# A change to a kernel

A Trainium2 kernel in raw Bass. Each change is traced through the code before it is run; then its result is given, and at the end why.

## The inputs

The reference program's inputs, by name, type and shape:

~~~text
x: float32 [6250, 64]
src: int32 [200000]
dst: int32 [200000]
edge_attr_16: float32 [200000, 16]
edge_weight: float32 [200000]
edge_weight_n2: float32 [200000]
L0_gnn_W1n: float32 [64, 128]
L0_gnn_b1n: float32 [128]
L0_gnn_W1r: float32 [64, 128]
L0_gnn_Wl1: float32 [64, 128]
L0_gnn_bl1: float32 [128]
L0_gnn_W2n: float32 [128, 64]
L0_gnn_b2n: float32 [64]
L0_gnn_W2r: float32 [128, 64]
L0_gnn_Wl2: float32 [128, 64]
L0_gnn_bl2: float32 [64]
L2_gnn_W: float32 [64, 64]
L2_gnn_b: float32 [64]
L2_gnn_deg_coeff: float32 [2]
L2_gnn_coeff_param: float32 [3]
L2_gnn_scale_param: float32 [1]
L3_gnn_W: float32 [64, 64]
L3_gnn_w_att: float32 [1, 144]
L3_gnn_bias: float32 [64]
~~~

## The kernel

This version passes the check below. Parts that the changes do not touch are left out, as marked.

~~~python
from contextlib import ExitStack
import numpy as np
import concourse.bass as bass
from concourse import mybir
F32 = mybir.dt.float32
I32 = mybir.dt.int32
I16 = mybir.dt.int16
BF16 = mybir.dt.bfloat16
ALU = mybir.AluOpType
ACT = mybir.ActivationFunctionType
AX = mybir.AxisListType.X
P = 128
N = 6250
E = 200000
D = 64
NB = 49
NP = P * NB
LASTN = N - (NB - 1) * P
C = 1563
LASTE = E - (P - 1) * C
EP = P * C
ZROW = EP
K = 48
W = 66
NT = 4
TR = NP + P
# ... lines 27 to 32 stand in the diff
FORCE = 0.5
class Queue:
    def __init__(self, sem):
        self.sem, self.count, self.items = sem, 0, []
    def op(self, make, *tokens):
        self.count += 1
        self.items.append((make, tokens, self.sem, 1))
        return self.sem, self.count
    def raw(self, make, *tokens):
        self.items.append((make, tokens, None, 0))
    def dma(self, make, slot, *tokens):
        slot[1] += 16
        self.items.append((make, tokens, slot[0], 16))
        return slot[0], slot[1]
# ... lines 47 to 56 left out
class Section:
    def __init__(self, name, sem):
        self.name, self.new, self.slots = name, sem, []
        self.sp, self.act, self.pool, self.pe, self.dve = (Queue(sem(f"{name}_{n}")) for n in ("sp", "act", "pool", "pe", "dve"))
        self.all = (self.sp, self.act, self.pool, self.pe, self.dve)
    def slot(self, name):
        self.slots.append([self.new(f"{self.name}_{name}"), 0])
        return self.slots[-1]
# ... lines 65 to 74 left out
def gnn_kernel(nc, x, src, dst, eattr, ew, ew2, W1n, b1n, W1r, Wl1, bl1, W2n, b2n, W2r, Wl2, bl2,
               W2g, b2g, dcoef, cpar, spar, W3, watt, bias3, out):
    with ExitStack() as ctx:
# ... lines 78 to 81 left out
        def dram(name, shape, dt=F32):
            return nc.dram_tensor(name, shape, dt, kind="Internal").ap()
# ... lines 84 to 86 left out
        AXD = dram("AXD", (EP + NP, 1))
        T2 = dram("T2", (NP, D))
        T3 = dram("T3", (NP, D))
        T4 = dram("T4", (NP, W))
        T5 = dram("T5", (NP, W))
        SRT = dram("SRT", (C, P), I16)
# ... lines 93 to 100 stand in the diff
            if start is not None:
                uoff[0] = start
            uoff[0] += n
            assert uoff[0] <= 22000
            return U[:, uoff[0] - n:uoff[0]]
        srci = sb("srci", [P, C], I32)
        dsti = sb("dsti", [P, C], I32)
        dstf = sb("dstf", [P, C])
        cont = sb("cont", [P, C])
        base = sb("base", [P, C])
        ea = sb("ea", [P, C])
        E3 = sb("E3", [P, NC, BF])
        X = sb("X", [P, NB, D])
        A = sb("A", [P, NB, W])
        T = sb("T", [P, NB, W])
        ident = sb("ident", [P, P])
# ... lines 117 to 119 left out
        iotaf = sb("iotaf", [P, P])
        iotab = sb("iotab", [P, P], BF16)
        iotap = sb("iotap", [P, 1])
        WmT = sb("WmT", [P, P])
        Wp = sb("Wp", [P, P])
        Wst = sb("Wst", [P, P])
        W2c = sb("W2c", [P, P])
        wtmp = sb("wtmp", [P, P])
        bias1 = sb("bias1", [P, 2])
        bias1s = sb("bias1s", [P, 1])
        brow = sb("brow", [P, 3, D])
# ... lines 131 to 133 left out
        sc = sb("sc", [P, 48])
        deg = sb("deg", [P, NB])
        rdeg = sb("rdeg", [P, NB])
        dis = sb("dis", [P, NB])
        nod = sb("nod", [P, 8, NB])
# ... lines 139 to 142 left out
        flag = sb("flag", [1, 4], I32)
        carry = sb("carry", [P, 2, W])
        inc = sb("inc", [P, W])
        edge = sb("edge", [P, 8, NB])
        idx2 = sb("idx2", [P, 2, K], I32)
        catT = sb("catT", [P, 2, P])
        hT = sb("hT", [P, 2, P])
        small = sb("small", [P, P])
        small2 = sb("small2", [P, P])
        trf = sb("trf", [P, 1])
        spare = sb("spare", [P, NB])
        onesf = sb("onesf", [P, P])
        ps = [ctx.enter_context(nc.psum_tensor(f"ps{i}", [P, 512], F32)) for i in range(8)]
# ... lines 156 to 162 stand in the diff
            return [v for v in t if v]
        def node_rows(dr):
            return dr.rearrange("(b p) f -> p b f", p=P)
        def scan_block(dve, ring, b, i, width, d0, init, tok, d0tok=()):
            k0, n = BLOCKS[b]
# ... lines 168 to 172 left out
        def layernorm(S, *tok):
            act, dve = S.act, S.dve
            l1 = dve.op(lambda e: e.tensor_reduce(nod[:, 0, :], X[:, :, :], AX, ALU.add), *tok)
            l2 = dve.op(lambda e: e.tensor_scalar(nod[:, 0, :], nod[:, 0, :], 1.0 / D, None, ALU.mult), l1)
            l3 = dve.op(lambda e: e.tensor_tensor(X[:, :, :], X[:, :, :], bc(nod[:, 0, :].unsqueeze(2), g3), ALU.subtract), l2)
            l4 = dve.op(lambda e: e.tensor_tensor(T[:, :, 0:D], X[:, :, :], X[:, :, :], ALU.mult), l3)
            l5 = dve.op(lambda e: e.tensor_reduce(nod[:, 1, :], T[:, :, 0:D], AX, ALU.add), l4)
            l6 = dve.op(lambda e: e.tensor_scalar(nod[:, 1, :], nod[:, 1, :], 1.0 / D, 1e-5, ALU.mult, ALU.add), l5)
# ... lines 181 to 186 stand in the diff
            for b in range(NB):
                i = b % 2
                c3 = pe.op(lambda e, b=b, i=i: e.transpose(ps[i][0:D, 0:P], X[:, b, :], ident[:, :]), f0[i])
                f0[i] = c4 = act.op(lambda e, i=i: e.activation(catT[0:D, i, :], ps[i][0:D, 0:P], ACT.Copy), c3, f1[i])
                f1[i] = c5 = pe.op(lambda e, i=i: e.matmul(ps[2 + i][:, 0:D], catT[0:D, i, :], wt[:, :], start=True, stop=True), c4, f2[i])
                f2[i] = evac(b, ps[2 + i][:, 0:D], c5)
            return f2[(NB - 1) % 2]
        def sage(S, Rres, done, busy):
            act, pe, dve = S.act, S.pe, S.dve
            cat = [small, small2]
            f = {(n, i): [done, *busy] for n in ("cat", "p0", "catT", "p2", "hT", "p6") for i in range(2)}
            for b in range(NB):
                i = b % 2
                c1 = dve.op(lambda e, b=b, i=i: e.tensor_copy(cat[i][:, 0:D], A[:, b, 0:D]), *f["cat", i])
                c2 = dve.op(lambda e, b=b, i=i: e.tensor_copy(cat[i][:, D:P], X[:, b, :]))
                c3 = pe.op(lambda e, i=i: e.transpose(ps[i][:, 0:P], cat[i][:, :], ident[:, :]), c2, *f["p0", i])
                f["cat", i] = [c3]
                c4 = dve.op(lambda e, i=i: e.tensor_copy(catT[:, i, :], ps[i][:, 0:P]), c3, *f["catT", i])
                f["p0", i] = [c4]
                c5 = pe.op(lambda e, i=i: e.matmul(ps[2 + i][:, 0:P], Wst[:, :], catT[:, i, :], start=True, stop=True), c4, *f["p2", i])
                f["catT", i] = [c5]
                c6 = act.op(lambda e, i=i: e.activation(hT[:, i, :], ps[2 + i][:, 0:P], ACT.Relu, bias=bias1s[:, :]), c5, *f["hT", i])
                f["p2", i] = [c6]
                c7 = pe.op(lambda e, i=i: e.matmul(ps[6 + i][:, 0:P], hT[:, i, :], W2c[:, :], start=True, stop=True), c6, *f["p6", i])
                f["hT", i] = [c7]
                dve.op(lambda e, b=b, i=i: e.tensor_copy(T[:, b, 0:D], ps[6 + i][:, 0:D]), c7)
                c9 = dve.op(lambda e, b=b, i=i: e.tensor_tensor(Rres[:, b, :], ps[6 + i][:, D:P], brow[:, 0, :], ALU.add), c7)
                f["p6", i] = [c9]
            return c9
        def head(S):
# ... lines 217 to 228 left out
            load_edges(sp, dsti[:, :], dst, t_dpad)
            Wt1, Wt2 = Aflat[:, 0:C], Tflat[:, 0:C]
            load_edges(sp, Wt1, ew, t_z1)
            t_ld = load_edges(sp, Wt2, ew2, t_z2)
            sp.dma(lambda e: e.dma_start(X[:, 0:NB - 1, :], node_rows(x[0:(NB - 1) * P, :])), s_ldx)
# ... lines 234 to 239 stand in the diff
            lw(Wst[0:D, :], W1n)
            lw(Wst[D:P, :], W1r)
            lw(wtmp[D:P, :], Wl1)
            lw(W2c[:, 0:D], W2n)
            lw(W2c[:, D:P], W2r)
# ... lines 245 to 263 left out
            pool.op(lambda e: e.iota(spare[:, :], pattern=[[P, NB]], base=EP, channel_multiplier=1, **imp))
            pool.op(lambda e: e.iota(trf[:, :], pattern=[[0, 1]], base=NP, channel_multiplier=1, **imp))
            for m, cmp, fill, cm, st, o in ((ident, ALU.not_equal, 1.0, 1, -1, o0), (trilo, ALU.is_gt, 0.0, 1, -1, o1),
                                            (triup, ALU.is_gt, 0.0, -1, 1, o2), (triin, ALU.is_ge, 0.0, -1, 1, o4)):
                t_cst = pool.op(lambda e, m=m, cmp=cmp, fill=fill, cm=cm, st=st: e.affine_select(
# ... lines 269 to 274 stand in the diff
            t_slot0 = act.dma(lambda e: e.dma_start(slotv, E3[:, :, :].rearrange("p c f -> p (c f)")), S.slot("slot0"), e1, e2)
            zt = region(1600, 20400)
            t_zt = dve.op(lambda e: e.memset(zt, 0.0))
            act.dma(lambda e: e.dma_start(S66[ZROW:ZROW + 1, :], zt[0:1, 0:W]), s_zero, t_zt)
            t_zero = act.dma(lambda e: e.dma_start(AXD[0:EP, :].rearrange("(p k) f -> p (k f)", p=P), zt[:, 0:C]), s_zero, t_zt)
# ... lines 280 to 287 left out
            b4 = act.op(lambda e: e.activation(sc[:, 13:14], sc[:, 13:14], ACT.Ln, bias=1.0), b3)
            b5 = dve.op(lambda e: e.scalar_tensor_tensor(sc[:, 14:15], sc[:, 5:6], 0.0, sc[:, 13:14], ALU.max, ALU.add), b4)
            b6 = dve.op(lambda e: e.tensor_tensor(sc[:, 15:16], sc[:, 14:15], sc[:, 12:13], ALU.mult), b5, a4)
            t_sc = dve.op(lambda e: e.tensor_scalar(sc[:, 16:19], sc[:, 8:11], sc[:, 15:16], None, ALU.mult), b6)
            c1 = dve.op(lambda e: e.tensor_scalar(Wt2, Wt2, sc[:, 0:1], sc[:, 1:2], ALU.mult, ALU.add), t_ld, t_lw)
# ... lines 293 to 301 stand in the diff
            t2 = dve.op(lambda e: e.tensor_scalar(it[2], srci[:, :], 127, None, ALU.bitwise_and))
# ... lines 303 to 310 stand in the diff
            t6 = dve.op(lambda e: e.tensor_scalar(rank, dhi, dhi[:, C - 1:C], None, ALU.is_equal))
            lc = nod[:, 0, :]
            prev = [t6, t6]
            for j in range(NB):
                u = (junk0, junk1)[j % 2]
# ... lines 316 to 322 left out
            t_off = dve.op(lambda e: e.tensor_copy(off, ps[6][:, 0:NB]), m2)
            oh, cum, cp = (oh0, oh1), (cum0, cum1), [None, None]
            for j in range(NB):
                i = j % 2
                to = pool.op(lambda e, i=i, j=j: e.tensor_scalar(oh[i], shi, float(j), None, ALU.is_equal), d1, *some(cp[i]))
# ... lines 328 to 355 stand in the diff
            d1 = dve.op(lambda e: e.tensor_scalar(WmT[:, :], ps[7][:, 0:P], dstf[:, C - 1:C], None, ALU.is_equal), m1)
# ... lines 357 to 363 stand in the diff
            dve.op(lambda e: e.tensor_copy(iDst0[:, :], dsti[:, 0:1]))
            HB = 8
            ohl = junk0[:, 0:1024].bitcast(BF16).rearrange("p (a k j) -> p a k j", a=2, k=HB)
            ohh = junk1[:, 0:400].bitcast(BF16).rearrange("p (a k j) -> p a k j", a=2, k=HB)
            used = [t_pos, t_pos]
            for g in range((C + HB - 1) // HB):
                q, c0 = g % 2, g * HB
# ... lines 371 to 377 stand in the diff
                for k in range(m):
                    tp = pe.op(lambda e, q=q, k=k, c=c0 + k: e.matmul(
                        ps[4][:, 0:NB], ohl[:, q, k, :], ohh[:, q, k, 0:NB], start=(c == 0), stop=(c == C - 1)), td)
                used[q] = tp
            h1 = dve.op(lambda e: e.tensor_copy(deg[:, :], ps[4][:, 0:NB]), tp)
# ... lines 383 to 389 left out
            i3 = dve.op(lambda e: e.tensor_scalar(nod[:, 5, :], deg[:, :], 0.5, None, ALU.is_ge), h1)
            i4 = dve.op(lambda e: e.tensor_scalar(nod[:, 6, :], nod[:, 3, :], float(-1 - ZROW), None, ALU.add), h6)
            i5 = dve.op(lambda e: e.tensor_tensor(nod[:, 6, :], nod[:, 6, :], nod[:, 5, :], ALU.mult), i4, i3)
            dve.op(lambda e: e.tensor_scalar(iEnd[:, :], nod[:, 6, :], float(ZROW), None, ALU.add), i5)
            j1 = dve.op(lambda e: e.tensor_tensor(nod[:, 7, :], nod[:, 4, :], spare[:, :], ALU.subtract), i2)
# ... lines 395 to 401 stand in the diff
            eab = [r.rearrange("p (k f) -> p k f", f=16) for r in (oh0[:, 0:768], oh1[:, 0:768])]
            s_ea = [S.slot("ea0"), S.slot("ea1")]
            z_ea = [dve.op(lambda e, i=i: e.memset(eab[i], 0.0), t_pos) for i in range(2)]
            for b, (k0, n) in enumerate(BLOCKS):
                i = b % 2
                te = act.dma(lambda e, i=i, k0=k0, n=n: e.dma_start(
# ... lines 408 to 410 left out
                if nl:
                    te = act.dma(lambda e, i=i, k0=k0, nl=nl: e.dma_start(
                        eab[i][P - 1:P, 0:nl, :],
                        eattr[(P - 1) * C + k0:(P - 1) * C + k0 + nl, :].rearrange("(p k) f -> p k f", p=1)),
                        s_ea[i], z_ea[i])
# ... lines 416 to 423 stand in the diff
            Z = region(6144)
            s_g = [S.slot(f"g{i}") for i in range(5)]
            s_st = [S.slot(f"st{i}") for i in range(5)]
            s_n, s_zero, s_tr, s_tb = S.slot("n"), S.slot("zero"), S.slot("tr"), S.slot("tb")
            zt = ring[:, 4, :, :].rearrange("p k f -> p (k f)")
# ... lines 429 to 461 left out
            def sum_pass(table, tabtok):
# ... lines 463 to 478 left out
                ta = pool.dma(lambda e: e.indirect_dma_start(
                    out=S64, out_offset=ADDR(ap=iFirst[:, 0:1], axis=0), in_=inc[:, 0:D], in_offset=None,
                    compute_op=ALU.add), s_n, tc, t_zero, *done)
                for bb in range(NB):
                    t = pool.dma(lambda e, bb=bb: e.indirect_dma_start(
# ... lines 484 to 493 stand in the diff
            n1 = dve.op(lambda e: e.tensor_tensor(A[:, :, 0:D], A[:, :, 0:D], bc(rdeg[:, :].unsqueeze(2), g3), ALU.mult), t_agg)
            n2 = dve.op(lambda e: e.tensor_tensor(A[:, :, 0:D], A[:, :, 0:D], Rres, ALU.add), n1)
            n3 = dve.op(lambda e: e.tensor_tensor(X[:, :, :], X[:, :, :], A[:, :, 0:D], ALU.add), n2, t_t2)
            n4 = layernorm(S, n3)
# ... lines 498 to 500 left out
            n1 = dve.op(lambda e: e.tensor_tensor(A[:, :, 0:D], A[:, :, 0:D], bc(dis[:, :].unsqueeze(2), g3), ALU.mult), t_agg)
            n3 = dve.op(lambda e: e.tensor_tensor(X[:, :, :], X[:, :, :], A[:, :, 0:D], ALU.add), n1, t_t3)
            n4 = layernorm(S, n3)
            z66 = dve.op(lambda e: e.memset(T[:, :, D:W], 0.0), n4)
            t_p = project(S, Wg, n4, lambda b, pa, t: dve.op(
# ... lines 506 to 624 left out
            for t in range(NT):
                tl = sp.dma(lambda e, t=t: e.dma_start(A[:, :, 0:D], node_rows(ACC[t][0:NP, :])), s_al, last_sc[t], dn)
                dn = dve.op(lambda e: e.tensor_tensor(X[:, :, :], X[:, :, :], A[:, :, 0:D], ALU.add), tl, q4)
            layernorm(S, dn, t_g)
        def fast(S):
            sp, act, pool, pe, dve = S.all
            s_tb = S.slot("tb")
# ... lines 632 to 715 stand in the diff
                            Xs[:, j, :, :].rearrange("p s f -> p (s f)"), start=(j == 0), stop=(j == NB - 1)),
                            tl, t_xs, *some(acc[i % 2]))
# ... lines 718 to 728 stand in the diff
            n1 = dve.op(lambda e: e.tensor_tensor(A[:, :, 0:D], A[:, :, 0:D], bc(dis[:, :].unsqueeze(2), g3), ALU.mult), t)
            n3 = dve.op(lambda e: e.tensor_tensor(X[:, :, :], X[:, :, :], A[:, :, 0:D], ALU.add), n1)
            n4 = layernorm(S, n3)
            t_p = project(S, Wg, n4, lambda b, pa, t: dve.op(
                lambda e: e.tensor_tensor(T[:, b, 0:D], pa, brow[:, 1, :], ALU.add), t))
            q1 = dve.op(lambda e: e.tensor_tensor(A[:, :, 0:D], T[:, :, 0:D], T[:, :, 0:D], ALU.mult), t_p)
            q2 = dve.op(lambda e: e.tensor_reduce(nod[:, 1, :], A[:, :, 0:D], AX, ALU.add), q1)
            q3 = act.op(lambda e: e.activation(T[:, :, D], nod[:, 1, :], ACT.Sqrt), q2)
            q4 = dve.op(lambda e: e.scalar_tensor_tensor(X[:, :, :], T[:, :, 0:D], sc[:, 18:19], X[:, :, :], ALU.mult, ALU.add), q2)
            G = 7
# ... lines 739 to 752 stand in the diff
            abank = [None] * 2
            scal = {}
# ... lines 755 to 776 stand in the diff
                cbank[h] = act.op(lambda e: e.activation(
                    W_, ps[h][:, 0:65 * G].rearrange("p (k f) -> p k f", f=65), ACT.Copy), tc, *some(wfree[j % 2]))
                got[n] = (cbank[h], tr)
            def products(n):
                h, j, i0 = n % 2, n // NQ, G * (n % NQ)
# ... lines 782 to 788 left out
            def coefficient(j, *tok):
                a, b_, c_, d_ = (edge[:, x_ + j % 2, :] for x_ in (0, 2, 4, 6))
                v1 = dve.op(lambda e: e.tensor_scalar(a, a, 1e-8, None, ALU.max), *tok)
                v2 = dve.op(lambda e: e.reciprocal(c_, a), v1)
                v3 = dve.op(lambda e: e.tensor_tensor(b_, b_, c_, ALU.mult), v2)
# ... lines 794 to 807 stand in the diff
                for k in range(G):
                    s_, i = G * (m % 3) + k, G * (m % NQ) + k
                    cfree[s_] = tp = pe.op(lambda e, s_=s_, i=i: e.matmul(
                        ps[4 + j % 2][:, 0:D], co[:, s_, :], Wc[:, j % 2, i, 0:D], start=(i == 0), stop=(i == NB - 1)),
# ... lines 812 to 818 left out
            hot, got, wt, done = {}, {}, {}, {}
# ... lines 820 to 839 left out
        def tail(S):
# ... lines 841 to 870 left out
            t_ai = dve.op(lambda e: e.tensor_tensor(ea[:, :], ea[:, :], ail[:, :], ALU.add), t_ai)
            free, done = [()] * 5, [None] * 5
            prev = None
            for b, (k0, n) in enumerate(BLOCKS):
                i = b % 5
                tg = gather_block(b, i, T5, W, *free[i], *([t_t5] if b == 0 else []))
                R = ring[:, i, 0:n, :]
# ... lines 878 to 925 left out
            for bb in range(NB):
                t = pool.dma(lambda e, bb=bb: e.indirect_dma_start(
                    out=A[:, bb, :], out_offset=None, in_=S66,
                    in_offset=ADDR(ap=iEnd[:, bb:bb + 1], axis=0)), s_n, ta, q4)
            n1 = dve.op(lambda e: e.tensor_scalar(nod[:, 1, :], A[:, :, D], 1e-16, None, ALU.add), t)
            n2 = dve.op(lambda e: e.reciprocal(nod[:, 2, :], nod[:, 1, :]), n1)
            n3 = dve.op(lambda e: e.tensor_tensor(A[:, :, 0:D], A[:, :, 0:D], bc(nod[:, 2, :].unsqueeze(2), g3), ALU.mult), n2)
            n4 = dve.op(lambda e: e.tensor_tensor(A[:, :, 0:D], A[:, :, 0:D], bc(brow[:, 2, :].unsqueeze(1), g3), ALU.add), n3)
            n5 = dve.op(lambda e: e.tensor_tensor(X[:, :, :], X[:, :, :], A[:, :, 0:D], ALU.add), n4)
            n6 = layernorm(S, n5, t_t5)
# ... lines 936 to 942 stand in the diff
        met = [sem("met_head"), sem("met_layers"), sem("met_end")]
        block = ctx.enter_context(nc.Block())
        def program(eng, n):
            H.run(eng, H.all[n], met[0])
# ... lines 947 to 974 left out
def kernel(**inputs):
# ... lines 976 to 979 left out
    for name in _INS:
        a = np.ascontiguousarray(inputs[name])
        arrays[f"in_{name}_dram"] = a
        args.append(nc.dram_tensor(f"in_{name}_dram", a.shape, mybir.dt.from_np(a.dtype), kind="ExternalInput").ap())
    args.append(nc.dram_tensor("out_0_dram", (N, D), F32, kind="ExternalOutput").ap())
# ... lines 985 to 987 left out
~~~

## The check

Each version is built for the chip and then run in the instruction-level simulator with its race detector on. The run must end, and the outputs must be finite and agree with the reference within bounds. A version can fail by a data race, a semaphore race, a deadlock, NaN or inf, wrong values, a read of memory that it has not written, or a refusal by the build. The simulator fills memory that was never written with NaN and refuses most reads of bytes that still belong to an earlier tile. The race detector takes semaphore waits and drains, with what follows from them, as order. Queue order serves between TensorE's matmuls and transposes, except in the row-tile case below; on another engine it does not order a compute instruction's write after an earlier compute instruction's read, whatever the distance. It also counts as data races, when nothing orders them, two engines on one PSUM bank and 32-partition quadrant, reads included; two matmuls from different row tiles of one tiling mode into one bank and quadrant; and two Pool instructions in which different Q7 cores both read or both write the same 16 partitions, the cores being counted from each operand's start partition. A wait on an engine's compute instruction covers its earlier compute instructions. Most reads of SBUF or PSUM bytes last written under another tensor's name are refused, padding included.

## Change 1, to the kernel above

~~~diff
--- before.py
+++ after.py
@@ -27,6 +27,9 @@
 NC = NB * NB
 SLOTS = P * NC
 BF = 3
+EB = 4096
+LATE = 5632
+LIM = [min(C, EB // P * (i + 1) + (LATE - EB) // P) for i in range(NB)]
 BIG = 1e30
 BLOCKS = [(k, min(K, C - k)) for k in range(0, C, K)]
 ADDR = bass.IndirectOffsetOnAxis
@@ -93,8 +96,8 @@
         ACC = [dram(f"ACC{i}", (TR, D)) for i in range(NT)]
         SLOT = dram("SLOT", (SLOTS, BF))
         AD = dram("AD", (NB, P, NB * P), BF16)
-        SROW = dram("SROW", (NC, P), BF16)
-        DROW = dram("DROW", (NC, P), BF16)
+        ROWS = dram("ROWS", (NC, 2, P), BF16)
+        REC = dram("REC", (4, EP))
         U = sb("U", [P, 22000])
         uoff = [0]
         def region(n, start=None):
@@ -156,7 +159,7 @@
         g3 = [P, NB, D]
         Aflat = A[:, :, :].rearrange("p a b -> p (a b)")
         Tflat = T[:, :, :].rearrange("p a b -> p (a b)")
-        iPos = Tflat[:, C:2 * C].bitcast(I32)
+        E3v = E3[:, :, :].rearrange("p (i j) f -> p i j f", j=NB)
         def bc(ap, shape):
             return ap.to_broadcast(shape)
         def some(*t):
@@ -181,6 +184,13 @@
             l7 = act.op(lambda e: e.activation(nod[:, 2, :], nod[:, 1, :], ACT.Sqrt), l6)
             l8 = dve.op(lambda e: e.reciprocal(nod[:, 3, :], nod[:, 2, :]), l7)
             return dve.op(lambda e: e.tensor_tensor(X[:, :, :], X[:, :, :], bc(nod[:, 3, :].unsqueeze(2), g3), ALU.mult), l8)
+        def split(S, srct, to, n, tmp, *tok):
+            act, dve = S.act, S.dve
+            a = act.op(lambda e: e.activation(to[:, :, 0, 0:n], srct, ACT.Copy), *tok)
+            b = dve.op(lambda e: e.tensor_tensor(tmp, srct, to[:, :, 0, 0:n], ALU.subtract), a, *tok)
+            c = act.op(lambda e: e.activation(to[:, :, 1, 0:n], tmp, ACT.Copy), b)
+            d_ = dve.op(lambda e: e.tensor_tensor(tmp, tmp, to[:, :, 1, 0:n], ALU.subtract), c)
+            return dve.op(lambda e: e.tensor_copy(to[:, :, 2, 0:n], tmp), d_)
         def project(S, wt, done, evac):
             act, pe = S.act, S.pe
             f0, f1, f2 = [done, done], [done, done], [done, done]
@@ -234,6 +244,8 @@
             t_ldx = sp.dma(lambda e: e.dma_start(X[0:LASTN, NB - 1, :], x[(NB - 1) * P:N, :]), s_ldx, t_x0)
             def lw(dstap, srcap):
                 return act.dma(lambda e: e.dma_start(dstap, srcap), s_lw)
+            t_ei = pool.op(lambda e: e.iota(cont[:, :], pattern=[[1, C]], base=0, channel_multiplier=C,
+                                            allow_small_or_imprecise_dtypes=True))
             lw(sc[:, 0:2], dcoef.partition_broadcast(P))
             lw(sc[:, 2:5], cpar.partition_broadcast(P))
             lw(sc[:, 5:6], spar.partition_broadcast(P))
@@ -269,6 +281,7 @@
                     out=m[:, :], in_=m[:, :], compare_op=cmp, fill=fill, base=0, pattern=[[st, P]],
                     channel_multiplier=cm), o)
             s_zero = S.slot("zero")
+            s_e3 = [S.slot(f"e3{i}") for i in range(4)]
             e1 = dve.op(lambda e: e.memset(E3[:, :, 0:2], -1.0))
             e2 = dve.op(lambda e: e.memset(E3[:, :, 2:3], 0.0))
             slotv = SLOT.rearrange("(p c) f -> p (c f)", p=P)
@@ -293,9 +306,8 @@
             c2 = act.op(lambda e: e.activation(base[:, :], Wt2, ACT.Abs), c1)
             c3 = act.op(lambda e: e.activation(base[:, :], base[:, :], ACT.Exp, scale=-1.0), c2)
             c4 = act.op(lambda e: e.activation(base[:, :], base[:, :], ACT.Ln, bias=1.0), c3)
-            rec = region(C * BF, 0).rearrange("p (k f) -> p k f", f=BF)
-            shi, dhi, cblk, junk0, junk1, oh0, oh1, cum0, cum1 = (region(C) for _ in range(9))
-            rank = region(C)
+            slo, shi, cblk, cum1, dlo, dhi, junk0, junk1, oh0, oh1, cum0, rank = (region(C, 0 if n == 0 else None) for n in range(12))
+            stg = [region(512).rearrange("p (f j) -> p f j", f=4) for _ in range(3)]
             it = [r.bitcast(I32) for r in (junk0, junk1, cum0, cum1)]
             t0 = dve.op(lambda e: e.tensor_scalar(it[0], srci[:, :], 7, None, ALU.logical_shift_right), t_ld, s_pad)
             t1 = dve.op(lambda e: e.tensor_scalar(it[1], dsti[:, :], 7, None, ALU.logical_shift_right), t_ld)
@@ -303,8 +315,8 @@
             t3 = dve.op(lambda e: e.tensor_scalar(it[3], dsti[:, :], 127, None, ALU.bitwise_and))
             dve.op(lambda e: e.tensor_copy(shi, it[0]), t3)
             t5 = dve.op(lambda e: e.tensor_copy(dhi, it[1]))
-            act.op(lambda e: e.activation(rec[:, :, 0], it[2], ACT.Copy), t3)
-            t_r0 = act.op(lambda e: e.activation(rec[:, :, 1], it[3], ACT.Copy), t3)
+            act.op(lambda e: e.activation(slo, it[2], ACT.Copy), t3)
+            t_r0 = act.op(lambda e: e.activation(dlo, it[3], ACT.Copy), t3)
             t_df = act.op(lambda e: e.activation(dstf[:, :], dsti[:, :], ACT.Copy), t_ld)
             dve.op(lambda e: e.memset(cblk[:, 0:1], 1.0))
             dve.op(lambda e: e.tensor_tensor(cblk[:, 1:C], dhi[:, 1:C], dhi[:, 0:C - 1], ALU.is_equal), t5)
@@ -328,28 +340,58 @@
                 ts = dve.op(lambda e, i=i, j=j: e.tensor_tensor_scan(cum[i], cblk, oh[i], off[:, j:j + 1], ALU.mult, ALU.add),
                             to, t_off, t_r0, *some(cp[i]))
                 cp[i] = dve.op(lambda e, i=i: e.copy_predicated(rank, oh[i].bitcast(I32), cum[i]), ts, *some(cp[1 - i]))
-            e1 = dve.op(lambda e: e.tensor_scalar(cum0, rank, float(P), -1.0, ALU.min, ALU.add), *cp)
-            e2 = dve.op(lambda e: e.scalar_tensor_tensor(cum1, shi, float(NB), dhi, ALU.mult, ALU.add), *cp)
-            t_pos = dve.op(lambda e: e.scalar_tensor_tensor(iPos[:, :], cum0, float(NC), cum1, ALU.mult, ALU.add), e1, e2)
-            f1 = dve.op(lambda e: e.tensor_reduce(sc[:, 36:37], rank, AX, ALU.max))
+            s_rc = S.slot("rc")
+            for f, plane in ((0, slo), (1, dlo)):
+                sp.dma(lambda e, f=f, plane=plane: e.dma_start(REC[f].rearrange("(p k) -> p k", k=C), plane), s_rc, t_r0)
             c5 = dve.op(lambda e: e.scalar_tensor_tensor(base[:, :], Wt2, 0.0, base[:, :], ALU.max, ALU.add), c4)
             c6 = dve.op(lambda e: e.tensor_tensor(base[:, :], base[:, :], Wt1, ALU.mult), c5)
             c7 = dve.op(lambda e: e.tensor_tensor(Wt2, srci[:, :], dsti[:, :], ALU.not_equal), c6)
             c8 = dve.op(lambda e: e.tensor_tensor(base[:, :], base[:, :], Wt2, ALU.mult), c7)
-            t_rec = dve.op(lambda e: e.tensor_copy(rec[:, :, 2], base[:, :]), c8)
-            s_slot = S.slot("slot")
-            for k in range(C):
-                t_slot = pool.dma(lambda e, k=k: e.indirect_dma_start(
-                    out=SLOT, out_offset=ADDR(ap=iPos[:, k:k + 1], axis=0), in_=rec[:, k, :], in_offset=None),
-                    s_slot, t_pos, t_rec, t_r0, t_slot0)
+            sp.dma(lambda e: e.dma_start(REC[2].rearrange("(p k) -> p k", k=C), base[:, :]), s_rc, c8)
+            e1 = dve.op(lambda e: e.tensor_scalar(cum0, rank, float(P), -1.0, ALU.min, ALU.add), *cp)
+            e2 = dve.op(lambda e: e.scalar_tensor_tensor(cum1, dhi, float(NB), shi, ALU.mult, ALU.add), *cp)
+            f1 = dve.op(lambda e: e.tensor_reduce(sc[:, 36:37], rank, AX, ALU.max), *cp)
+            t_pos = dve.op(lambda e: e.scalar_tensor_tensor(rank, cum0, float(NC), cum1, ALU.mult, ALU.add), e1, e2, f1)
+            t_rc = sp.dma(lambda e: e.dma_start(REC[3].rearrange("(p k) -> p k", k=C), rank), s_rc, t_pos)
+            g1 = dve.op(lambda e: e.scalar_tensor_tensor(junk0, dhi, float(-EB), cont[:, :], ALU.mult, ALU.add), t_ei, *prev)
+            g2 = dve.op(lambda e: e.tensor_reduce(sc[:, 38:39], junk0, AX, ALU.max), g1)
+            f1 = dve.op(lambda e: e.scalar_tensor_tensor(sc[:, 36:37], sc[:, 38:39], float(P + 1 - LATE), sc[:, 36:37], ALU.add, ALU.max), g2, f1)
+            recA = U[:, 0:BF * C].rearrange("p (c f) -> p c f", f=BF)
+            iPos = U[:, BF * C:4 * C].bitcast(I32)
+            recv = REC.rearrange("f (c q) -> c f q", q=P)
+            s_sg = [S.slot(f"sg{i}") for i in range(3)]
+            gfree, bfree, placed = [None] * 3, [()] * 4, []
+            for t, c0 in enumerate(range(0, C, P)):
+                m, i, b = min(P, C - c0), t % 3, t % 4
+                tl = sp.dma(lambda e, c0=c0, m=m, i=i: e.dma_start(stg[i][0:m, :, :], recv[c0:c0 + m, :, :]),
+                            s_sg[i], t_rc, *some(gfree[i]))
+                for f in range(4):
+                    gfree[i] = tp = pe.op(lambda e, m=m, i=i, b=b, f=f: e.transpose(
+                        ps[b][:, P * f:P * f + m], stg[i][0:m, f, :], ident[0:m, 0:m]), tl, *bfree[b])
+                ta = act.op(lambda e, m=m, c0=c0, b=b: e.activation(
+                    recA[:, c0:c0 + m, :].rearrange("p c f -> p f c"),
+                    ps[b][:, 0:BF * P].rearrange("p (f j) -> p f j", j=P)[:, :, 0:m], ACT.Copy), tp, t_rc)
+                td = dve.op(lambda e, m=m, c0=c0, b=b: e.tensor_copy(iPos[:, c0:c0 + m], ps[b][:, BF * P:BF * P + m]), tp, t_rc)
+                bfree[b] = (ta, td)
+                placed.append((ta, td))
+            s_slot = [S.slot(f"place{i}") for i in range(4)]
+            ready = [None] * NB
+            for i in range(NB):
+                for k in range(LIM[i - 1] if i else 0, LIM[i]):
+                    ready[i] = pool.dma(lambda e, k=k: e.indirect_dma_start(
+                        out=SLOT, out_offset=ADDR(ap=iPos[:, k:k + 1], axis=0), in_=recA[:, k, :], in_offset=None),
+                        s_slot[i % 4], t_slot0, *placed[k // P], *(some(ready[i - 4]) if i >= 4 else ()))
+            for i in range(NB):
+                ready[i] = sp.dma(lambda e, i=i: e.dma_start(E3v[:, i, :, :], slotv[:, i * NB * BF:(i + 1) * NB * BF].rearrange("p (j f) -> p j f", f=BF)),
+                                  s_e3[i % 4], *[ready[r] for r in range(max(0, i - 3), i + 1)])
             f2 = pe.op(lambda e: e.transpose(ps[7][0:1, 0:P], sc[:, 36:37], ident[:, :]), f1, d1)
             f3 = dve.op(lambda e: e.tensor_reduce(sc[0:1, 37:38], ps[7][0:1, 0:P], AX, ALU.max), f2)
-            t_flag = dve.op(lambda e: e.tensor_scalar(flag[0:1, 0:1], sc[0:1, 37:38], float(P) + FORCE, None, ALU.is_gt), f3)
+            dve.op(lambda e: e.tensor_scalar(flag[0:1, 0:1], sc[0:1, 37:38], float(P) + FORCE, None, ALU.is_gt), f3)
             dve.op(lambda e: e.tensor_tensor(Wst[D:P, :], Wst[D:P, :], wtmp[D:P, :], ALU.add), t_lw)
             dve.op(lambda e: e.tensor_tensor(W2c[:, D:P], W2c[:, D:P], small[:, 0:D], ALU.add), t_lw)
             dve.op(lambda e: e.tensor_tensor(brow[:, 0, :], brow[:, 0, :], small2[:, 0:D], ALU.add), t_lw)
             dve.op(lambda e: e.tensor_tensor(bias1s[:, :], bias1[:, 0:1], bias1[:, 1:2], ALU.add), t_lw)
-            dve.op(lambda e: e.memset(cont[:, 0:1], 0.0))
+            dve.op(lambda e: e.memset(cont[:, 0:1], 0.0), f1)
             dve.op(lambda e: e.tensor_tensor(cont[:, 1:C], dstf[:, 1:C], dstf[:, 0:C - 1], ALU.is_equal), t_df)
             m1 = pe.op(lambda e: e.matmul(ps[7][:, 0:P], bc(dstf[:, 0:1], [P, P]), ident[:, :], start=True, stop=True), t_df, f3)
             m2 = pe.op(lambda e: e.matmul(ps[6][:, 0:P], bc(dstf[:, C - 1:C], [P, P]), ident[:, :], start=True, stop=True), t_off)
@@ -357,7 +399,7 @@
             dve.op(lambda e: e.tensor_tensor(WmT[:, :], WmT[:, :], triup[:, :], ALU.mult), d1)
             d2 = dve.op(lambda e: e.tensor_scalar(Wp[:, :], ps[6][:, 0:P], dstf[:, 0:1], None, ALU.is_equal), m2)
             dve.op(lambda e: e.tensor_tensor(Wp[:, :], Wp[:, :], trilo[:, :], ALU.mult), d2)
-            g1 = dve.op(lambda e: e.tensor_scalar(cum0, dstf[:, :], dstf[:, 0:1], None, ALU.is_equal), t_pos)
+            g1 = dve.op(lambda e: e.tensor_scalar(cum0, dstf[:, :], dstf[:, 0:1], None, ALU.is_equal), t_pos, t_df)
             g2 = dve.op(lambda e: e.tensor_reduce(sc[:, 20:21], cum0, AX, ALU.add), g1)
             g3_ = dve.op(lambda e: e.tensor_scalar(sc[:, 21:22], iotap[:, :], float(C), -1.0, ALU.mult, ALU.add))
             dve.op(lambda e: e.tensor_tensor(iFirst[:, :], sc[:, 20:21], sc[:, 21:22], ALU.add), g2, g3_)
@@ -371,7 +413,7 @@
                 m = min(HB, C - c0)
                 dve.op(lambda e, q=q, c0=c0, m=m: e.tensor_tensor(
                     ohl[:, q, 0:m, :], bc(iotaf[:, :].unsqueeze(1), [P, m, P]),
-                    bc(rec[:, c0:c0 + m, 1].unsqueeze(2), [P, m, P]), ALU.is_equal), used[q], t_r0)
+                    bc(dlo[:, c0:c0 + m].unsqueeze(2), [P, m, P]), ALU.is_equal), used[q], t_r0)
                 td = dve.op(lambda e, q=q, c0=c0, m=m: e.tensor_tensor(
                     ohh[:, q, 0:m, 0:NB], bc(iotaf[:, 0:NB].unsqueeze(1), [P, m, NB]),
                     bc(dhi[:, c0:c0 + m].unsqueeze(2), [P, m, NB]), ALU.is_equal))
@@ -395,7 +437,7 @@
             j2 = dve.op(lambda e: e.tensor_tensor(nod[:, 7, :], nod[:, 7, :], nod[:, 5, :], ALU.mult), j1, i3)
             dve.op(lambda e: e.tensor_tensor(iStart[:, :], nod[:, 7, :], spare[:, :], ALU.add), j2)
             k1 = dve.op(lambda e: e.tensor_scalar(nod[:, 1, :], deg[:, :], 1.0, None, ALU.max), h1)
-            dve.op(lambda e: e.reciprocal(rdeg[:, :], nod[:, 1, :]), k1)
+            t_rdeg = dve.op(lambda e: e.reciprocal(rdeg[:, :], nod[:, 1, :]), k1)
             k3 = act.op(lambda e: e.activation(nod[:, 0, :], nod[:, 1, :], ACT.Sqrt), k1)
             k4 = dve.op(lambda e: e.reciprocal(dis[:, :], nod[:, 0, :]), k3)
             dve.op(lambda e: e.tensor_tensor(dis[:, :], dis[:, :], nod[:, 5, :], ALU.mult), k4)
@@ -416,8 +458,97 @@
                 y1 = dve.op(lambda e, i=i, n=n: e.tensor_tensor(eab[i][:, 0:n, :], eab[i][:, 0:n, :],
                                                                 bc(war[:, 64:80].unsqueeze(1), [P, n, 16]), ALU.mult), te, t_lw)
                 z_ea[i] = dve.op(lambda e, i=i, k0=k0, n=n: e.tensor_reduce(ea[:, k0:k0 + n], eab[i][:, 0:n, :], AX, ALU.add), y1)
-            sp.dma(lambda e: e.dma_start(E3[:, :, :].rearrange("p c f -> p (c f)"), slotv), S.slot("e3"), t_slot)
-            return t_flag
+            pairs(S, ready, [t_rdeg, te, t_zero, *z_ea, *used], recA)
+        def pairs(S, ready, before, recA):
+            sp, act, pool, pe, dve = S.all
+            NA, ONB = 3, 8
+            arow = [region(NB * 64, 4 * C if i == 0 else None).bitcast(BF16) for i in range(NA)]
+            Xs = region(NB * 96).bitcast(BF16).rearrange("p (b s f) -> p b s f", s=3, f=D)
+            OS = region(ONB * 64).bitcast(BF16).rearrange("p (k j) -> p k j", j=P)
+            OD = region(ONB * 64).bitcast(BF16).rearrange("p (k j) -> p k j", j=P)
+            rst = [region(P).bitcast(BF16) for _ in range(2)]
+            s_st = [S.slot(f"st{i}") for i in range(NA)]
+            s_rw = [S.slot("rw0"), S.slot("rw1")]
+            cat = [small, small2]
+            rowv = ROWS.rearrange("(j i) f r -> i j (f r)", i=NB)
+            t_xs = split(S, X[:, :, :], Xs, D, A[:, :, 0:D], *before)
+            groups = [(g, min(4, NB - g)) for g in range(0, NB, 4)]
+            ohd, bank = [()] * (ONB // 4), [()] * 3
+            stored, used, acc = [()] * NA, [()] * NA, [()] * 2
+            f = {n: [()] * 2 for n in ("cat", "catT", "hT", "rst")}
+            f.update(tr=[()], h=[()], out=[()], rows=[()])
+            def after(i):
+                q = i % 2
+                t = {}
+                def concat():
+                    t[1] = dve.op(lambda e: e.tensor_scalar(cat[q][:, 0:D], A[:, i, 0:D], rdeg[:, i:i + 1], None, ALU.mult),
+                                  *acc[q], *f["cat"][q])
+                    t[2] = act.op(lambda e: e.activation(cat[q][:, D:P], X[:, i, :], ACT.Copy), *f["cat"][q], t_xs)
+                def turn():
+                    t[3] = pe.op(lambda e: e.transpose(ps[3][:, 256:384], cat[q][:, :], ident[:, :]), t[1], t[2], *f["tr"][0])
+                    f["cat"][q] = (t[3],)
+                    t[4] = act.op(lambda e: e.activation(catT[:, q, :], ps[3][:, 256:384], ACT.Copy), t[3], *f["catT"][q])
+                    f["tr"][0] = (t[4],)
+                def hidden():
+                    t[5] = pe.op(lambda e: e.matmul(ps[4][:, 0:P], Wst[:, :], catT[:, q, :], start=True, stop=True), t[4], *f["h"][0])
+                    f["catT"][q] = (t[5],)
+                    t[6] = act.op(lambda e: e.activation(hT[:, q, :], ps[4][:, 0:P], ACT.Relu, bias=bias1s[:, :]), t[5], *f["hT"][q])
+                    f["h"][0] = (t[6],)
+                def finish():
+                    t[7] = pe.op(lambda e: e.matmul(ps[5][:, 0:P], hT[:, q, :], W2c[:, :], start=True, stop=True), t[6], *f["out"][0])
+                    f["hT"][q] = (t[7],)
+                    a = act.op(lambda e: e.activation(T[:, i, 0:D], ps[5][:, 0:D], ACT.Copy), t[7])
+                    t[8] = dve.op(lambda e: e.tensor_tensor(X[:, i, :], X[:, i, :], ps[5][:, D:P], ALU.add), t[7])
+                    f["out"][0] = (a, t[8])
+                def bias():
+                    dve.op(lambda e: e.tensor_tensor(X[:, i, :], X[:, i, :], brow[:, 0, :], ALU.add), t[8])
+                def rows():
+                    for x_ in range(2):
+                        a = pe.op(lambda e, x_=x_: e.transpose(ps[3][0:NB, P * x_:P * x_ + P], E3v[:, i, :, x_], ident[:, :]),
+                                  ready[i], *f["rows"][0])
+                    b = act.op(lambda e: e.activation(rst[q][0:NB, :], ps[3][0:NB, 0:2 * P], ACT.Copy), a, *f["rst"][q])
+                    f["rows"][0] = (b,)
+                    f["rst"][q] = (act.dma(lambda e: e.dma_start(rowv[i], rst[q][0:NB, :]), s_rw[q], b),)
+                return {2: concat, 4: turn, 6: hidden, 8: finish, 9: bias, 10: rows}
+            def use(i, g, m, tc):
+                q = i % 2
+                for k in range(m):
+                    j = g + k
+                    t = pe.op(lambda e, j=j: e.matmul(
+                        ps[6 + q][:, 0:192], arow[i % NA][:, P * j:P * j + P],
+                        Xs[:, j, :, :].rearrange("p s f -> p (s f)"), start=(j == 0), stop=(j == NB - 1)),
+                        tc, t_xs, *acc[q])
+                if g + m == NB:
+                    acc[q] = (dve.op(lambda e: e.tensor_reduce(
+                        A[:, i, 0:D], ps[6 + q][:, 0:192].rearrange("p (s f) -> p f s", f=D), AX, ALU.add), t),)
+                    stored[i % NA] = (act.dma(lambda e: e.dma_start(AD[i], arow[i % NA]), s_st[i % NA], tc),)
+                    used[i % NA] = (t,)
+            pend, steps, gg = None, {}, 0
+            for i in range(NB):
+                for n, (g, m) in enumerate(groups):
+                    o, pb_ = gg % (ONB // 4) * 4, gg % 3
+                    gg += 1
+                    for k in range(m):
+                        c = i * NB + g + k
+                        dve.op(lambda e, c=c, s=o + k: e.tensor_scalar(OS[:, s, :], iotab[:, :], E3[:, c, 0:1], None, ALU.is_equal),
+                               ready[i], *ohd[o // 4])
+                        td = dve.op(lambda e, c=c, s=o + k: e.tensor_scalar(OD[:, s, :], iotab[:, :], E3[:, c, 1:2], None, ALU.is_equal))
+                    for k in range(m):
+                        tp = pe.op(lambda e, k=k, s=o + k, b=pb_: e.matmul(
+                            ps[b][:, P * k:P * k + P], OS[:, s, :], OD[:, s, :], start=True, stop=True), td, *bank[pb_])
+                    ohd[o // 4] = (tp,)
+                    tc = act.op(lambda e, i=i, g=g, m=m, b=pb_: e.activation(
+                        arow[i % NA][:, P * g:P * (g + m)], ps[b][:, 0:P * m], ACT.Copy), tp, *stored[i % NA], *used[i % NA])
+                    bank[pb_] = (tc,)
+                    if pend:
+                        use(*pend)
+                    pend = (i, g, m, tc)
+                    if n in steps:
+                        steps[n]()
+                steps = after(i)
+            use(*pend)
+            for n in sorted(steps):
+                steps[n]()
         def slow(S):
             sp, act, pool, pe, dve = S.all
             ring = region(5 * K * W, 0).rearrange("p (s k f) -> p s k f", s=5, f=W)
@@ -484,10 +615,14 @@
                         out=A[:, bb, 0:D], out_offset=None, in_=S64,
                         in_offset=ADDR(ap=iEnd[:, bb:bb + 1], axis=0)), s_n, ta)
                 return t
+            s_x = S.slot("x")
+            z1 = dve.op(lambda e: e.memset(X[:, NB - 1, :], 0.0))
+            sp.dma(lambda e: e.dma_start(X[:, 0:NB - 1, :], node_rows(x[0:(NB - 1) * P, :])), s_x)
+            t_x = sp.dma(lambda e: e.dma_start(X[0:LASTN, NB - 1, :], x[(NB - 1) * P:N, :]), s_x, z1)
             t_agg = sum_pass(x, (t_srt,))
             Rres = Z[:, 0:NB * D].rearrange("p (b f) -> p b f", f=D)
             n1 = dve.op(lambda e: e.tensor_tensor(A[:, :, 0:D], A[:, :, 0:D], bc(rdeg[:, :].unsqueeze(2), g3), ALU.mult), t_agg)
-            c9 = sage(S, Rres, n1, ps7)
+            c9 = sage(S, Rres, n1, [*ps7, t_x])
             ps7[:] = [c9]
             t_t2 = sp.dma(lambda e: e.dma_start(node_rows(T2), T[:, :, 0:D]), s_tb, c9)
             t_agg = sum_pass(T2, (t_t2,))
@@ -632,84 +767,18 @@
             NA = 4
             arow = [region(NB * 64, 0 if i == 0 else None).bitcast(BF16) for i in range(NA)]
             Xs = region(NB * 96).bitcast(BF16).rearrange("p (b s f) -> p b s f", s=3, f=D)
-            ONB = 8
-            OS = region(ONB * 64).bitcast(BF16).rearrange("p (k j) -> p k j", j=P)
-            OD = region(ONB * 64).bitcast(BF16).rearrange("p (k j) -> p k j", j=P)
-            Rres = region(NB * D).rearrange("p (b f) -> p b f", f=D)
-            s_st = [S.slot(f"st{i}") for i in range(NA)]
             s_ar = [S.slot(f"ar{i}") for i in range(NA)]
-            def split(srct, to, n, tmp, *tok):
-                a = act.op(lambda e: e.activation(to[:, :, 0, 0:n], srct, ACT.Copy), *tok)
-                b = dve.op(lambda e: e.tensor_tensor(tmp, srct, to[:, :, 0, 0:n], ALU.subtract), a, *tok)
-                c = act.op(lambda e: e.activation(to[:, :, 1, 0:n], tmp, ACT.Copy), b)
-                d_ = dve.op(lambda e: e.tensor_tensor(tmp, tmp, to[:, :, 1, 0:n], ALU.subtract), c)
-                return dve.op(lambda e: e.tensor_copy(to[:, :, 2, 0:n], tmp), d_)
             acc = [None, None]
             def evac(i, tp):
                 q = i % 2
                 acc[q] = dve.op(lambda e, i=i, q=q: e.tensor_reduce(
                     A[:, i, 0:D], ps[6 + q][:, 0:192].rearrange("p (s f) -> p f s", f=D), AX, ALU.add), tp)
                 return acc[q]
-            t_xs = split(X[:, :, :], Xs, D, A[:, :, 0:D])
-            groups = [(g, min(4, NB - g)) for g in range(0, NB, 4)]
-            ohd = [None] * (ONB // 4)
-            bank = [None] * 4
-            stored = [None] * NA
-            pend = None
-            gg = 0
-            def use(p):
-                i, g, m, tc = p
-                for k in range(m):
-                    j = g + k
-                    t = pe.op(lambda e, i=i, j=j: e.matmul(
-                        ps[6 + i % 2][:, 0:192], arow[i % NA][:, P * j:P * j + P],
-                        Xs[:, j, :, :].rearrange("p s f -> p (s f)"), start=(j == 0), stop=(j == NB - 1)),
-                        tc, t_xs, *some(acc[i % 2]))
-                if g + m == NB:
-                    evac(i, t)
-                    stored[i % NA] = sp.dma(lambda e, i=i: e.dma_start(AD[i], arow[i % NA]), s_st[i % NA], tc)
-                    used[i % NA] = t
-            used = [None] * NA
-            for i in range(NB):
-                for g, m in groups:
-                    o, pb_ = gg % (ONB // 4) * 4, gg % 4
-                    gg += 1
-                    for k in range(m):
-                        c = (g + k) * NB + i
-                        dve.op(lambda e, c=c, s=o + k: e.tensor_scalar(OS[:, s, :], iotab[:, :], E3[:, c, 0:1], None, ALU.is_equal),
-                               *some(ohd[o // 4]))
-                        td = dve.op(lambda e, c=c, s=o + k: e.tensor_scalar(OD[:, s, :], iotab[:, :], E3[:, c, 1:2], None, ALU.is_equal))
-                    for k in range(m):
-                        tp = pe.op(lambda e, k=k, s=o + k, b=pb_: e.matmul(
-                            ps[b][:, P * k:P * k + P], OS[:, s, :], OD[:, s, :], start=True, stop=True), td, *some(bank[pb_]))
-                    ohd[o // 4] = tp
-                    tc = bank[pb_] = act.op(lambda e, i=i, g=g, m=m, b=pb_: e.activation(
-                        arow[i % NA][:, P * g:P * (g + m)], ps[b][:, 0:P * m], ACT.Copy), tp, *some(stored[i % NA], used[i % NA]))
-                    if pend:
-                        use(pend)
-                    pend = (i, g, m, tc)
-            use(pend)
-            rst = [catT[:, i, :].bitcast(BF16)[:, 0:P] for i in range(2)]
-            s_rw = [S.slot("rw0"), S.slot("rw1")]
-            rw, rp = [None, None], [None, None]
-            n = 0
-            for f, dr in ((0, SROW), (1, DROW)):
-                for c0 in range(0, NC, P):
-                    m = min(P, NC - c0)
-                    q = n % 2
-                    n += 1
-                    t = pe.op(lambda e, c0=c0, m=m, f=f, q=q: e.transpose(ps[q][0:m, 0:P], E3[:, c0:c0 + m, f], ident[:, :]),
-                              bank[q], *some(rp[q]))
-                    rp[q] = act.op(lambda e, m=m, q=q: e.activation(rst[q][0:m, :], ps[q][0:m, 0:P], ACT.Copy), t, *some(rw[q]))
-                    rw[q] = sp.dma(lambda e, c0=c0, m=m, q=q, dr=dr: e.dma_start(dr[c0:c0 + m, :], rst[q][0:m, :]), s_rw[q], rp[q])
-            t_rows = rw
-            n1 = dve.op(lambda e: e.tensor_tensor(A[:, :, 0:D], A[:, :, 0:D], bc(rdeg[:, :].unsqueeze(2), g3), ALU.mult), *acc)
-            c9 = sage(S, Rres, n1, [*rp, *bank, *rw])
-            def count_pass(table, ready):
-                t_xs = split(table, Xs, D, A[:, :, 0:D], ready)
+            def count_pass(table, *ready):
+                t_xs = split(S, table, Xs, D, A[:, :, 0:D], *ready)
                 for i in range(NB):
                     r = i % NA
-                    tl = sp.dma(lambda e, i=i, r=r: e.dma_start(arow[r], AD[i]), s_ar[r], *some(used[r]), *[s for s in stored])
+                    tl = sp.dma(lambda e, i=i, r=r: e.dma_start(arow[r], AD[i]), s_ar[r], *some(used[r]))
                     for j in range(NB):
                         t = pe.op(lambda e, i=i, j=j, r=r: e.matmul(
                             ps[6 + i % 2][:, 0:192], arow[r][:, P * j:P * j + P],
@@ -718,11 +787,10 @@
                     used[r] = t
                     last = evac(i, t)
                 return last
-            acc[0] = acc[1] = c9
-            t = count_pass(T[:, :, 0:D], c9)
+            used = [None] * NA
+            t = count_pass(T[:, :, 0:D])
             n1 = dve.op(lambda e: e.tensor_tensor(A[:, :, 0:D], A[:, :, 0:D], bc(rdeg[:, :].unsqueeze(2), g3), ALU.mult), t)
-            n2 = dve.op(lambda e: e.tensor_tensor(A[:, :, 0:D], A[:, :, 0:D], Rres, ALU.add), n1)
-            n3 = dve.op(lambda e: e.tensor_tensor(X[:, :, :], X[:, :, :], A[:, :, 0:D], ALU.add), n2)
+            n3 = dve.op(lambda e: e.tensor_tensor(X[:, :, :], X[:, :, :], A[:, :, 0:D], ALU.add), n1)
             n4 = layernorm(S, n3)
             n5 = dve.op(lambda e: e.tensor_tensor(T[:, :, 0:D], X[:, :, :], bc(dis[:, :].unsqueeze(2), g3), ALU.mult), n4)
             t = count_pass(T[:, :, 0:D], n5)
@@ -739,14 +807,13 @@
             NR = 6
             NQ = NB // G
             Ws = region(NB * 99, 0).bitcast(BF16).rearrange("p (b s f) -> p b s f", s=3, f=W)
-            rS = [region(G * 64).bitcast(BF16) for _ in range(NR)]
-            rD = [region(G * 64).bitcast(BF16) for _ in range(NR)]
+            rw = [region(2 * G * 64).bitcast(BF16) for _ in range(NR)]
             Wc = region(2 * NB * 65).rearrange("p (a b f) -> p a b f", a=2, f=65)
             pr = [region(G * D).rearrange("p (k f) -> p k f", f=D) for _ in range(2)]
             NCO = 3 * G
             POOLK = (1, 3, 5)
             co = region(NCO * P).rearrange("p (k j) -> p k j", j=P)
-            t_ws = split(T[:, :, 0:65], Ws, 65, A[:, :, 0:65], q3, t_p, q4)
+            t_ws = split(S, T[:, :, 0:65], Ws, 65, A[:, :, 0:65], q3, t_p, q4)
             s_rs = [S.slot(f"rs{i}") for i in range(NR)]
             rfree, cbank, rbank, wfree, prf = [()] * NR, [None] * 2, [None] * 2, [None] * 2, [None] * 2
             cfree = [None] * NCO
@@ -755,22 +822,20 @@
             st = dict(n=0, c=0)
             def columns(n):
                 r, c0 = n % NR, G * n
-                sp.dma(lambda e: e.dma_start(rS[r], SROW[c0:c0 + G, :].rearrange("c r -> (c r)").partition_broadcast(P)),
-                       s_rs[r], *rfree[r], *t_rows, t_ws)
-                tl = sp.dma(lambda e: e.dma_start(rD[r], DROW[c0:c0 + G, :].rearrange("c r -> (c r)").partition_broadcast(P)), s_rs[r])
-                dve.op(lambda e: e.tensor_scalar(rS[r], rS[r], iotap[:, 0:1], None, ALU.is_equal), tl)
-                hot[n] = dve.op(lambda e: e.tensor_scalar(rD[r], rD[r], iotap[:, 0:1], None, ALU.is_equal))
+                tl = sp.dma(lambda e: e.dma_start(rw[r], ROWS[c0:c0 + G, :, :].rearrange("c f r -> (c f r)").partition_broadcast(P)),
+                            s_rs[r], *rfree[r], t_ws)
+                hot[n] = dve.op(lambda e: e.tensor_scalar(rw[r], rw[r], iotap[:, 0:1], None, ALU.is_equal), tl)
             def ends(n):
                 r, h, j, i0 = n % NR, n % 2, n // NQ, G * (n % NQ)
                 for k in range(G):
                     for s_ in range(3):
                         tc = pe.op(lambda e, k=k, s_=s_: e.matmul(
-                            ps[h][:, 65 * k:65 * k + 65], rD[r][:, P * k:P * k + P], Ws[:, i0 + k, s_, 0:65],
+                            ps[h][:, 65 * k:65 * k + 65], rw[r][:, 2 * P * k + P:2 * P * k + 2 * P], Ws[:, i0 + k, s_, 0:65],
                             start=(s_ == 0), stop=(s_ == 2)), hot[n], t_ws, *some(cbank[h]))
                 for k in range(G):
                     for s_ in range(3):
                         tr = pe.op(lambda e, k=k, s_=s_: e.matmul(
-                            ps[2 + h][:, 65 * k:65 * k + 65], rS[r][:, P * k:P * k + P], Ws[:, j, s_, 0:65],
+                            ps[2 + h][:, 65 * k:65 * k + 65], rw[r][:, 2 * P * k:2 * P * k + P], Ws[:, j, s_, 0:65],
                             start=(s_ == 0), stop=(s_ == 2)), *some(rbank[h]))
                 rfree[r] = (tr,)
                 W_ = Wc[:, j % 2, i0:i0 + G, :]
@@ -794,14 +859,14 @@
                 v4 = dve.op(lambda e: e.tensor_scalar(a, b_, 0.0, sc[:, 16:17], ALU.max, ALU.mult), v3)
                 v5 = dve.op(lambda e: e.tensor_scalar(c_, b_, 0.0, sc[:, 17:18], ALU.min, ALU.mult), v3)
                 v6 = dve.op(lambda e: e.tensor_tensor(a, a, c_, ALU.add), v4, v5)
-                scal[j] = dve.op(lambda e: e.tensor_tensor(d_, a, E3[:, j * NB:j * NB + NB, 2], ALU.mult), v6)
+                scal[j] = dve.op(lambda e: e.tensor_tensor(d_, a, E3v[:, :, j, 2], ALU.mult), v6)
             def weights(m):
                 j = m // NQ
                 for k in range(G):
-                    s_, c, i = G * (m % 3) + k, G * m + k, G * (m % NQ) + k
+                    s_, i = G * (m % 3) + k, G * (m % NQ) + k
                     q = pool if k in POOLK else dve
-                    wt[s_] = q.op(lambda e, s_=s_, c=c, i=i: e.tensor_scalar(
-                        co[:, s_, :], iotaf[:, :], E3[:, c, 0:1], edge[:, 6 + j % 2, i:i + 1], ALU.is_equal, ALU.mult),
+                    wt[s_] = q.op(lambda e, s_=s_, i=i: e.tensor_scalar(
+                        co[:, s_, :], iotaf[:, :], E3v[:, i, j, 0:1], edge[:, 6 + j % 2, i:i + 1], ALU.is_equal, ALU.mult),
                         scal[j], *some(cfree[s_]))
             def spread(m):
                 j = m // NQ
@@ -936,7 +1001,7 @@
             sp.dma(lambda e: e.dma_start(node_rows(out[0:(NB - 1) * P, :]), X[:, 0:NB - 1, :]), s_out, n6)
             sp.dma(lambda e: e.dma_start(out[(NB - 1) * P:N, :], X[0:LASTN, NB - 1, :]), s_out, n6)
         H, SL, FA, TA = (Section(n, sem) for n in ("h", "s", "f", "t"))
-        t_flag = head(H)
+        head(H)
         slow(SL)
         fast(FA)
         tail(TA)
~~~

### Trace

**Step 1. The hunks in order.**
- Constants: EB=4096, LATE=5632, `LIM[i]=min(C, 32*(i+1)+12)`.
- DRAM: SROW and DROW become ROWS (NC,2,P), and REC (4,EP) is new.
- iPos leaves T, and `E3v` views E3 as (i j). `split` becomes shared.
- `cont` receives an edge-number iota on Pool. Four e3 slots are added.
- The head regions are twelve of C words plus three `stg` of 512.
- Planes go to REC, come back into `stg`, and are transposed through ps[0..3] into `recA` and `iPos`. The scatter runs in 49 groups on four place semaphores, and E3 is loaded per block.
- A lateness test enters sc[:,36]. `ohl` reads `dlo`, and `t_rdeg` is named.
- New `pairs`: counts in ps[0..2], transposes in ps[3], dense work in ps[4], ps[5], sums in ps[6], ps[7].
- `slow` reloads X. `fast` loses its first phase and reads rw from ROWS. `head` is called without keeping a result.

**Step 2. Do the head regions fit?** With C=1563, slo is at 0, shi 1563, cblk 3126, cum1 4689, dlo 6252, dhi 7815, junk0 9378, junk1 10941, oh0 12504, oh1 14067, cum0 15630, and rank 17193 up to 18756. The three `stg` end at 20292. The earlier `zt = region(1600, 20400)` starts above that. No overlap.

**Step 3. Is anything in slo, shi, cblk or cum1 still needed when `recA` and `iPos` are written?** `recA` covers 0..4689 and `iPos` covers 4689..6252. Both `ta` and `td` wait on `t_rc`. The s_rc slot takes four DMAs, and `t_rc` is the value 64, which is all of them. The last waits `t_pos`, which follows `e1, e2, f1` and through them `*cp`. The read of slo by DMA and the scans' reads of cblk are thus finished. Closed by `tp, t_rc`.

**Step 4. The staging loop by hand.** 13 trips.
- t=0: m=128, i=0, b=0.
- t=3: i=0, and its DMA waits `gfree[0]`, the last transpose of t=0. That transpose had waited on `tl`, so s_sg[0] is 16 before it moves to 32.
- t=4: b=0 again, and PE waits `*bfree[0]`, both readers.
- t=12: c0=1536, m=27, transpose [27,128] with `ident[0:27,0:27]` into [128,27]. Four fields use columns 0, 128, 256 and 384, one 2 KiB bank.

The staging semaphores and the bank reuse hold.

**Step 5. Who reads bank b after the fourth transpose?** Two instructions do:
- `ta = act.op(... ps[b][:, 0:BF * P] ... ACT.Copy), tp, t_rc)` reads columns 0..383 on ScalarE.
- `td = dve.op(... tensor_copy(iPos[:, c0:c0 + m], ps[b][:, BF * P:BF * P + m]), tp, t_rc)` reads columns from 384 on VectorE.

Both cover all 128 partitions, hence all four quadrants of one bank. Is one ordered behind the other? `td` does not name `ta`, and `ta` does not name `td`. Both tokens, `tp` (PE) and `t_rc` (SP DMA), are common to both. At t=0 `bfree[0]` is empty. From t=4 on, `bfree` orders only the next PE write behind the two. Nothing between them in either queue at t=0 passes a semaphore from ScalarE to VectorE or back. For t=1 the ACT read waits on PE's transposes, which waited only on `tl` and `()`. So the pair is unordered on each of the 13 trips. The Trainium skill's page on PSUM says that ScalarE read with VectorE read on one bank and quadrant collides even at disjoint columns, and the check counts reads. This is a data race.

**Step 6. Does the same pattern recur?** In `finish`, `a = act.op(... ps[5][:, 0:D] ...), t[7])` and `t[8] = dve.op(... ps[5][:, D:P] ...), t[7])` both wait on `t[7]` alone. ps[5] is one bank, and neither waits for the other. This repeats for i=0..48. In the removed path, `sage` made both reads of `ps[6 + i]` on DVE, so that protection went with the rewrite.

**Step 7. Does the scatter finish before each E3 load?** LIM[0]=44, LIM[1]=76, LIM[48]=min(1563,1580)=1563, so all columns are covered. Group i uses place slot i%4 and waits `ready[i-4]`, so its count is exact. The E3 load of block i waits its Pool group and the loads i-1, i-2, i-3. By induction all groups up to i are done. Load i-4 precedes load i through load i-1, so s_e3[i%4] is exact too. Could a later group write block i? `e - EB*dhi >= LATE` gives P+1 in sc[:,36] and raises the flag, while LATE-1 gives P and does not. Without the flag the bytes are disjoint. How pads are filled is left out.

**Step 8. Is `cont` overwritten before the lateness test reads it?** `memset(cont[:, 0:1], 0.0)), f1` waits for `f1`, which waits `g2` after `g1`. That wait on the same queue also precedes the `cont[:, 1:C]` write and the `ohl` writes into junk0. Closed by `f1`.

**Step 9. `pairs` space and aliasing.** The arows run from 6252 to 15660, Xs to 20364, OS to 20876, OD to 21388 and rst to 21644, below 22000. `recA` and `iPos` below 6252 stay whole while the scatter reads them. Xs covers `stg` from 18756, but `*used` holds PE tokens later than the staging transposes. arow[0] covers dlo; its first writer waits `tp`, PE waits `td`, and `td` follows the DVE reads. In bounds and ordered.

**Step 10. ROWS and E3v indexing.** `rowv[i]` writes rows j*NB+i, each as src then dst. `columns(n)` reads rows 7n..7n+6, which is j=n//7. `ends` takes dst at 2Pk+P and src at 2Pk. E3v[:, i, j] matches `dhi*NB + shi`. Values agree.

**Step 11. Weighing.** No build refusal, deadlock or unwritten read appears in the printed lines. The earliest fault is step 5, ScalarE and VectorE reading one PSUM bank with no order. It is met on the first staging trip and depends on no input value; step 6 repeats it later. The forecast is a data race by PSUM bank conflict.

Verdict before the run: it fails with a data race (chance of passing: 4 in 100).

### Result

The version failed with a data race.

~~~text
PsumBankConflict: PSUM bank conflict (core 0): DVE READ(ps0) and the earlier Activation READ(ps0) both use PSUM bank 0, partitions 0-31, and nothing orders them: the earlier instruction is Activation instruction #31 and engine DVE is only synchronized with Activation instructions through #29.
Prior Instruction I-1843 : ACT Activation wait:S[h_rc]>=64 out=[dt.float32@U_set:[[22000, 128], [1, 3], [3, 128]]] in=[dt.float32@ps0_set:[[512, 128], [1, 384]], 0, 1, 0] func=ActivationFunctionType.Copy  update:S[h_act]++1
Current Instruction I-81897 : DVE TensorCopy wait:S[h_rc]>=64 out=[dt.int32@U_set+4689:[[22000, 128], [1, 128]]] in=[dt.float32@ps0_set+384:[[512, 128], [1, 128]]]  update:S[h_dve]++1
~~~

## Trying a fix

Step 5 found this: the ACT read of ps0 with 384 elements is `ta`, the DVE read at ps0+384 is `td`, and both wait only for h_rc>=64 and `tp`. One must wait for the other. Step 6 names the same slip on ps[5]. Besides, no printed line makes `split` wait for `t_ldx`.

~~~diff
--- before.py
+++ after.py
@@ -372,5 +372,5 @@
                     recA[:, c0:c0 + m, :].rearrange("p c f -> p f c"),
                     ps[b][:, 0:BF * P].rearrange("p (f j) -> p f j", j=P)[:, :, 0:m], ACT.Copy), tp, t_rc)
-                td = dve.op(lambda e, m=m, c0=c0, b=b: e.tensor_copy(iPos[:, c0:c0 + m], ps[b][:, BF * P:BF * P + m]), tp, t_rc)
+                td = dve.op(lambda e, m=m, c0=c0, b=b: e.tensor_copy(iPos[:, c0:c0 + m], ps[b][:, BF * P:BF * P + m]), tp, t_rc, ta)
                 bfree[b] = (ta, td)
                 placed.append((ta, td))
@@ -459,5 +459,5 @@
                                                                 bc(war[:, 64:80].unsqueeze(1), [P, n, 16]), ALU.mult), te, t_lw)
                 z_ea[i] = dve.op(lambda e, i=i, k0=k0, n=n: e.tensor_reduce(ea[:, k0:k0 + n], eab[i][:, 0:n, :], AX, ALU.add), y1)
-            pairs(S, ready, [t_rdeg, te, t_zero, *z_ea, *used], recA)
+            pairs(S, ready, [t_rdeg, te, t_zero, t_ldx, *z_ea, *used], recA)
         def pairs(S, ready, before, recA):
             sp, act, pool, pe, dve = S.all
@@ -499,5 +499,5 @@
                     f["hT"][q] = (t[7],)
                     a = act.op(lambda e: e.activation(T[:, i, 0:D], ps[5][:, 0:D], ACT.Copy), t[7])
-                    t[8] = dve.op(lambda e: e.tensor_tensor(X[:, i, :], X[:, i, :], ps[5][:, D:P], ALU.add), t[7])
+                    t[8] = dve.op(lambda e: e.tensor_tensor(X[:, i, :], X[:, i, :], ps[5][:, D:P], ALU.add), t[7], a)
                     f["out"][0] = (a, t[8])
                 def bias():
~~~

`td` now follows `ta` on every staging trip, and `t[8]` follows `a` on ps[5]; neither ACT read waits for its DVE partner, so no cycle arises. The ps[3] uses are ordered through later PE waits on ACT. Waiting for `t_ldx` orders the X load before `split`; it would be wrong only if a left-out DMA shared that slot. A second hidden fault in the long rewrite is the main risk. Chance of passing: 77 in 100.

The patched version passed the check.

The run confirms that with three added waits the race is gone and nothing else fails; the patched version was not run on a chip. Ordering `td` behind `ta` and `t[8]` behind `a` cures the fault, giving up only the overlap of each pair of reads. The `t_ldx` wait guesses at left-out lines: they may already supply that order. No run tested the `t[8]` or `t_ldx` hunk alone.

## Why change 1 failed

The deciding rule is in the check and in the Trainium skill's page on PSUM: two engines on one bank and quadrant need an order, reads included, even at disjoint columns.

Neither read pair stood in the earlier kernel. Its records did not pass through PSUM on the way to the scatter, and `sage` read `ps[6 + i]` twice on DVE.

A chip would be harmed if the reads overlap: the skill measured ScalarE-read with VectorE-read raising the collision error and returning wrong data.

The trace in hindsight. The forecast was right, and by the reported cause. Step 5 decided it, and the pair is already unordered at t=0, which is the trip in the message.

The recounts hold: 12 regions of 1563 end at 18756, 13 trips with m=27 last, LIM 44, 76 and 1563, and the `pairs` regions end at 21644.

Step 6 named a second place, ps[5]. The failing run stopped before it, so no message reports that pair; the patched version orders it. The pass also supports steps 7 to 10, since the patch leaves the lines they rest on as they were, apart from the added wait for `t_ldx` before `split`. Step 7 left pad filling open as not printed.

To carry over. When a rewrite has ScalarE and VectorE each evacuate part of one PSUM bank in the same 32-partition quadrant, check that the waits, directly or through other instructions, order one read before the other. A shared producer token and a wait on the next PE write do not order the two reads, even at disjoint columns.
